# Pool queue: what stands in front of the indirect DMAs of the routing scatter, the row gather and the combine gather

A Trainium2 kernel in raw Bass, reviewed for correctness before it was run.

## The reference

~~~python
import numpy as np
import jax
import jax.numpy as jnp
def _softmax(x, axis=-1):
    return jax.nn.softmax(x, axis=axis)
def _gelu(x):
    return jax.nn.gelu(x, approximate=True)
def _silu(x):
    return jax.nn.silu(x)
def _sigmoid(x):
    return jax.nn.sigmoid(x)
def _layernorm(x, axis=-1, eps=1e-05):
    m = jnp.mean(x, axis=axis, keepdims=True)
    v = jnp.var(x, axis=axis, keepdims=True)
    return (x - m) / jnp.sqrt(v + eps)
def _scatter_add(tgt, idx, src, axis=0):
    return tgt.at[idx].add(src)
def _segment_sum(src, seg, n):
    return jax.ops.segment_sum(src, seg, n)
kernel_name = 'mk_gnn_ffn_d1_gnn_r8_331f6f'
def setup_inputs(seed: int=0):
    np.random.seed(seed)
    _w = jnp.asarray
    def _rec_inputs():
        import jax
        import jax.numpy as jnp
        _gk = jax.random.key(seed)
        x = -8.776e-05 + 1 * jax.random.normal(jax.random.fold_in(_gk, 1), (1250, 512), jnp.float32)
        _s = jax.random.randint(jax.random.fold_in(_gk, 2), (10000,), 0, 1250, jnp.int32)
        _d = jax.random.randint(jax.random.fold_in(_gk, 3), (10000,), 0, 1250, jnp.int32)
        _loop = jnp.arange(1250, dtype=jnp.int32)
        src = jnp.concatenate([_s, _d, _loop])
        dst = jnp.concatenate([_d, _s, _loop])
        _o = jnp.argsort(dst, stable=True)
        src = src[_o]
        dst = dst[_o]
        return (x, src, dst)
    x, src, dst = _rec_inputs()
    def _L0_gnn_setup():
        import jax, jax.numpy as jnp
        import numpy as np
        N = 1250
        D = 512
        H = 4 * D
        E = 20000
        K = 8
        DELTA = D // K
        def _gcn_conv(x, W, b, src, dst, norm, n):
            msgs = x[src] * norm[:, None]
            agg = jax.ops.segment_sum(msgs, dst, num_segments=n)
            return agg @ W + b
        key = jax.random.key(seed)
        k0, k1, k2, k3, k4, k5 = jax.random.split(key, 6)
        x_all = jax.random.normal(k0, (N, D), dtype=jnp.float32)
        edge_index = jax.random.randint(k1, (2, E), 0, N, dtype=jnp.int64)
        s1 = 1.0 / np.sqrt(D)
        s2 = 1.0 / np.sqrt(H)
        W1 = jax.random.uniform(k2, (D, H), jnp.float32, -s1, s1)
        b1 = jnp.zeros((H,), jnp.float32)
        W2 = jax.random.uniform(k3, (H, D), jnp.float32, -s2, s2)
        b2 = jnp.zeros((D,), jnp.float32)
        return {'x_all': x_all, 'max_iter': 10, 'ix': 0, 'edge_index': edge_index, 'aug_loss': 0, 'W1': W1, 'b1': b1, 'W2': W2, 'b2': b2}
    _L0_gnn_all = _L0_gnn_setup()
    _L0_gnn_in = {k: v for k, v in _L0_gnn_all.items() if k in ('W1', 'b1', 'W2', 'b2')}
    del _L0_gnn_all
    def _L0_ffn_setup():
        import jax, jax.numpy as jnp
        import numpy as np
        B, S, D = (8, 512, 512)
        E, K, M = (16, 2, 1024)
        key = jax.random.key(seed)
        ks = jax.random.split(key, 5)
        return {'x': jax.random.normal(ks[0], (B, S, D), dtype=jnp.float32), 'wg': jax.random.normal(ks[1], (D, E), dtype=jnp.float32) * D ** (-0.5), 'w0': jax.random.normal(ks[2], (E, D, M), dtype=jnp.float32) * D ** (-0.5), 'w1': jax.random.normal(ks[3], (E, D, M), dtype=jnp.float32) * D ** (-0.5), 'wo': jax.random.normal(ks[4], (E, M, D), dtype=jnp.float32) * M ** (-0.5)}
    _L0_ffn_all = _L0_ffn_setup()
    _L0_ffn_in = {k: v for k, v in _L0_ffn_all.items() if k in ('wg', 'w0', 'w1', 'wo')}
    del _L0_ffn_all
    return {'x': x, 'src': src, 'dst': dst, 'L0_gnn_W1': _L0_gnn_in['W1'], 'L0_gnn_b1': _L0_gnn_in['b1'], 'L0_gnn_W2': _L0_gnn_in['W2'], 'L0_gnn_b2': _L0_gnn_in['b2'], 'L0_ffn_wg': _L0_ffn_in['wg'], 'L0_ffn_w0': _L0_ffn_in['w0'], 'L0_ffn_w1': _L0_ffn_in['w1'], 'L0_ffn_wo': _L0_ffn_in['wo']}
def reference(x, src, dst, L0_gnn_W1, L0_gnn_b1, L0_gnn_W2, L0_gnn_b2, L0_ffn_wg, L0_ffn_w0, L0_ffn_w1, L0_ffn_wo):
    import jax
    import jax.numpy as jnp
    def _L0_gnn_ref(x_all, max_iter, ix, edge_index, aug_loss, W1, b1, W2, b2):
        import jax, jax.numpy as jnp
        import numpy as np
        N = 1250
        D = 512
        H = 4 * D
        E = 20000
        K = 8
        DELTA = D // K
        def _gcn_conv(x, W, b, src, dst, norm, n):
            msgs = x[src] * norm[:, None]
            agg = jax.ops.segment_sum(msgs, dst, num_segments=n)
            return agg @ W + b
        n = x_all.shape[0]
        loop = jnp.arange(n, dtype=edge_index.dtype)
        src = jnp.concatenate([edge_index[0], loop])
        dst = jnp.concatenate([edge_index[1], loop])
        deg = jax.ops.segment_sum(jnp.ones_like(src, dtype=x_all.dtype), dst, num_segments=n)
        dinv = jnp.where(deg > 0, jax.lax.rsqrt(deg), 0.0)
        norm = dinv[src] * dinv[dst]
        x = _gcn_conv(x_all, W1, b1, src, dst, norm, n)
        z = jax.nn.relu(x)
        z = _gcn_conv(z, W2, b2, src, dst, norm, n)
        zk = z.reshape(n, K, DELTA)
        nrm = jnp.sqrt(jnp.sum(zk * zk, axis=2, keepdims=True))
        zk = zk / jnp.maximum(nrm, 1e-12)
        return zk.reshape(n, D)
    def _L0_ffn_ref(x, wg, w0, w1, wo):
        import jax, jax.numpy as jnp
        import numpy as np
        B, S, D = (8, 512, 512)
        E, K, M = (16, 2, 1024)
        gate_logits = jnp.einsum('bsd,de->bse', x, wg)
        top_vals, top_idx = jax.lax.top_k(gate_logits, K)
        top_w = jax.nn.softmax(top_vals.astype(jnp.float32), axis=-1).astype(x.dtype)
        dense_w = jnp.sum(jax.nn.one_hot(top_idx, E, dtype=x.dtype) * top_w[..., None], axis=-2)
        out = jnp.zeros_like(x)
        for e in range(E):
            h = jax.nn.silu(x @ w0[e]) * (x @ w1[e])
            out = out + dense_w[..., e:e + 1] * (h @ wo[e])
        return out
    edge_index = jnp.stack([src, dst])
    x = x + _L0_gnn_ref(_layernorm(x, axis=-1), 10, 0, edge_index, 0, L0_gnn_W1, L0_gnn_b1, L0_gnn_W2, L0_gnn_b2)
    x = x + _L0_ffn_ref(_layernorm(x, axis=-1)[None], L0_ffn_wg, L0_ffn_w0, L0_ffn_w1, L0_ffn_wo)[0]
    return x
_drawn_inputs = setup_inputs
def setup_inputs(seed=0):
    import zlib
    import numpy as np
    out = dict(_drawn_inputs(seed))
    spreads = {'L0_gnn_b1': (0.0, 0.1), 'L0_gnn_b2': (0.0, 0.1)}
    factors = {}
    for name, (base, spread) in spreads.items():
        noise = np.random.default_rng([zlib.crc32(name.encode()), seed]).standard_normal(out[name].shape)
        drawn = base * np.exp(spread * noise) if base else spread * noise
        out[name] = jnp.asarray(drawn.astype(out[name].dtype))
    for name, factor in factors.items():
        out[name] = (out[name] * factor).astype(out[name].dtype)
    return out
~~~

## The kernel before

This version passed the check below.

Parts that the change does not touch are left out, as marked.

~~~python
from contextlib import ExitStack
import concourse.bass as bass
from concourse import mybir
F32 = mybir.dt.float32
F16 = mybir.dt.float16
I32 = mybir.dt.int32
ALU = mybir.AluOpType
ACT = mybir.ActivationFunctionType
AX_X = mybir.AxisListType.X
P = 128
GROUP = 64
LN_EPS = 1e-5
NORM_EPS = 1e-12
SLOTS = 224
SB = SLOTS - P
NO_NODE = 1300
RING = 4
Y_RING = 3
def gnn_moe_kernel(nc, x, src, dst, W1, b1, W2, b2, wg, w0, w1, wo, out):
    N, D = x.shape
    H = W1.shape[1]
    NE = src.shape[0]
    X, _, M = w0.shape
    NT = -(-N // P)
    NP = NT * P
    LAST = N - (NT - 1) * P
    KT, HT, MT = D // P, H // P, M // P
    G = D // GROUP
    ET = -(-NE // P)
    EB = ET - P
    EFULL = NE // P - P
    EREST = NE - (NE // P) * P
    EC = ET + NT
    BMAX = (2 * N + X * SLOTS) // SLOTS
    NIDX = BMAX + 1
    BPE = -(-N // SLOTS)
    NCH = [(0, 512), (512, 512), (1024, NP - 1024)]
    CCH = [(0, 512), (512, 512), (1024, N - 1024)]
    ZC = 256
    assert NT == 10 and KT == 4 and MT == 8 and 0 < EB <= P and NE > 3 * P
    xn_rows = nc.dram_tensor("xn_rows", [N, D], F32).ap()
    slot_token = nc.dram_tensor("slot_token", [NIDX * SLOTS, 1], I32).ap()
    y_rows = nc.dram_tensor("y_rows", [BMAX * SLOTS, D], F32).ap()
    with ExitStack() as ctx:
        def sb(name, shape, dt=F32):
            return ctx.enter_context(nc.sbuf_tensor(name, shape, dt))
        def sem(name):
            return ctx.enter_context(nc.semaphore(name))
        xt = sb("xt", [P, NT, D])
        xs = sb("xs", [P, NT, D])
        CT = sb("CT", [P, NT, NP])
        aggn = sb("aggn", [P, KT, NP])
        w1big = sb("w1big", [P, KT, H])
        w2big = sb("w2big", [P, HT, D])
        zbig = sb("zbig", [P, HT, ZC])
        xn2 = aggn[:, :, :].rearrange("p k n -> p (k n)").rearrange("p (t d) -> p t d", d=D)
        onehot = zbig[:, :, :].rearrange("p h z -> p (h z)").bitcast(F16)
        OHW = 1408
        assert RING * OHW <= HT * ZC * 2 and N + P <= OHW
        w0s = w1big[:, :, 0:M]
        w1s = w1big[:, :, M:2 * M]
        wos = zbig[:, :, :].rearrange("p h z -> p (h z)").rearrange("p (j d) -> p j d", d=D)
        w2flat = w2big[:, :, :].rearrange("p h d -> p (h d)")
        crow = aggn[:, 0:2, :]
        xT = w2flat[:, 0:KT * SLOTS].rearrange("p (k s) -> p k s", k=KT)
        hT = w2flat[:, 1024:1024 + MT * SLOTS].rearrange("p (m s) -> p m s", m=MT)
        sil = w2flat[:, 3072:3072 + 2 * SLOTS].rearrange("p (m s) -> p m s", m=2)
        grow = w2flat[:, 4096:5120].rearrange("p (a d) -> p a d", a=2)
        ysb = w2flat[:, 5120:6144].rearrange("p (a d) -> p a d", a=2)
        ctflat = CT[:, :, :].rearrange("p k n -> p (k n)")
        zflat = zbig[:, :, :].rearrange("p h z -> p (h z)")
        erow = ctflat[:, 0:4 * P].bitcast(I32).rearrange("p (q e) -> p q e", q=4)
        erowf = ctflat[:, 4 * P:8 * P].rearrange("p (q e) -> p q e", q=4)
        jidx = ctflat[:, 1024:1536].rearrange("p (q j) -> p q j", q=2)
        jval = ctflat[:, 1536:2048].rearrange("p (q j) -> p q j", q=2)
        diag = zflat[:, 0:NP]
        scratch = w2flat[:, 0:5 * D].rearrange("p (a d) -> p a d", a=5)
        xnT = scratch[:, 4, :]
        LW = NT * X
        gate = ctflat[:, 4096:4096 + 12 * LW].rearrange("p (j l) -> p j l", j=12)
        btab = ctflat[0:1, 6144:6144 + 32 * X].rearrange("p (b e) -> p b e", b=32)
        ygath = CT[:, 0:Y_RING, 0:2 * D].rearrange("p r (k d) -> p r k d", k=2)
        iota_n = sb("iota_n", [P, NP], F16)
        ident = sb("ident", [P, P])
        ones = sb("ones", [P, P])
        upper = sb("upper", [P, P])
        ecol = sb("ecol", [P, 2, EC])
        spans = sb("spans", [P, 2, 2])
        rel = sb("rel", [P, 4, NT])
        tlo = sb("tlo", [P, 2, NT])
        span_c = sb("span_c", [P, 4])
        run_table = sb("run_table", [1, 3, 16], I32)
        mv = sb("mv", [P, NT, 2])
        st6 = sb("st6", [P, NT, 6])
        deg = sb("deg", [P, NT])
        small = sb("small", [P, 12, NT])
        dinv = sb("dinv", [P, NT])
        scl = sb("scl", [P, NT])
        dinv_row = sb("dinv_row", [P, NP])
        b1c = sb("b1c", [P, HT])
        b2b = sb("b2b", [P, D])
        wgs = sb("wgs", [P, KT, X])
        nsm = sb("nsm", [P, 8, G])
        c16 = sb("c16", [P, LW])
        valid = sb("valid", [P, NT])
        tok = sb("tok", [P, NT], I32)
        rt = sb("rt", [P, 10, X])
        slotf = sb("slotf", [P, 2, NT])
        sloti = sb("sloti", [P, 2, NT], I32)
        tops = sb("tops", [P, 8, NT])
        bidx = sb("bidx", [1, 32])
        block_expert = sb("block_expert", [1, 34], I32)
        bef = sb("bef", [1, 34])
        zeros_i = sb("zeros_i", [P, 64], I32)
        idx_all = sb("idx_all", [P, 2, NIDX], I32)
        idx_now = sb("idx_now", [P, 2], I32)
        ps = ctx.enter_context(nc.psum_tensor("ps", [P, 8, 512], F32))
        consts = sem("consts")
        edge_pad, x_pad, crow_pad = sem("edge_pad"), sem("x_pad"), sem("crow_pad")
        ld_edge, ld_x, ld_w1, ld_w2, ld_small = (sem(n) for n in ("ld_edge", "ld_x", "ld_w1", "ld_w2", "ld_small"))
        dve = sem("dve")
        edge_rows = sem("edge_rows")
        edge_cols_t = sem("edge_cols_t")
        rel_ready = sem("rel_ready")
        rel_t = sem("rel_t")
        span_ready = sem("span_ready")
        table_t = sem("table_t")
        table_ready = sem("table_ready")
        oh_ready = sem("oh_ready")
        oh_free = sem("oh_free")
        c_built = sem("c_built")
        c_row = sem("c_row")
        c_trans = sem("c_trans")
        ct_done = sem("ct_done")
        root_in = sem("root_in")
        root_out = sem("root_out")
        diag_ready = sem("diag_ready")
        bcast_ready = sem("bcast_ready")
        xs_ready = sem("xs_ready")
        agg_ps = sem("agg_ps")
        agg_done = sem("agg_done")
        z_ps = sem("z_ps")
        z_done = sem("z_done")
        y_ps = sem("y_ps")
        y_done = sem("y_done")
        o_ps = sem("o_ps")
        o_read = sem("o_read")
        sq_out = sem("sq_out")
        xn_done = sem("xn_done")
        xnT_ps = sem("xnT_ps")
        xnT_done = sem("xnT_done")
        gate_ps = sem("gate_ps")
        st_xn = sem("st_xn")
        exp_in = sem("exp_in")
        exp_out = sem("exp_out")
        routes = sem("routes")
        rank_ps = sem("rank_ps")
        slots_ready = sem("slots_ready")
        blocks_ready = sem("blocks_ready")
        list_zero = sem("list_zero")
        list_done = sem("list_done")
        idx_loaded = sem("idx_loaded")
        idx_ready = sem("idx_ready")
        gath_a, gath_b = sem("gath_a"), sem("gath_b")
        g_trans = sem("g_trans")
        xT_done = sem("xT_done")
        ld_w = [sem(f"ld_wp{i}") for i in range(6)]
        wo_used = sem("wo_used")
        gu_ps = sem("gu_ps")
        silu_done = sem("silu_done")
        h_done = sem("h_done")
        yb_ps = sem("yb_ps")
        yb_done = sem("yb_done")
        st_ya, st_yb = sem("st_ya"), sem("st_yb")
        ygat = [sem(f"ygat{i}") for i in range(Y_RING)]
        comb = sem("comb")
        st_out = sem("st_out")
        w_pieces = [
            (w0s[:, :, 0:M // 2], lambda e: w0[bass.ds(e, 1), :, 0:M // 2].rearrange("o (k p) m -> p (o k) m", p=P)),
            (w1s[:, :, 0:M // 2], lambda e: w1[bass.ds(e, 1), :, 0:M // 2].rearrange("o (k p) m -> p (o k) m", p=P)),
            (w0s[:, :, M // 2:M], lambda e: w0[bass.ds(e, 1), :, M // 2:M].rearrange("o (k p) m -> p (o k) m", p=P)),
            (w1s[:, :, M // 2:M], lambda e: w1[bass.ds(e, 1), :, M // 2:M].rearrange("o (k p) m -> p (o k) m", p=P)),
            (wos[:, 0:MT // 2, :], lambda e: wo[bass.ds(e, 1), 0:M // 2, :].rearrange("o (j p) d -> p (o j) d", p=P)),
            (wos[:, MT // 2:MT, :], lambda e: wo[bass.ds(e, 1), M // 2:M, :].rearrange("o (j p) d -> p (o j) d", p=P)),
        ]
        block = ctx.enter_context(nc.Block())
        @block.sync
        def _(sp):
            sp.wait_ge(edge_pad, 1)
            for q, e in ((2, dst), (0, src)):
                sp.dma_start(erow[:, q, :], e[0:P * P].rearrange("(j p) -> j p", p=P)).then_inc(ld_edge, 16)
                sp.dma_start(erow[0:EFULL, q + 1, :],
                             e[P * P:(P + EFULL) * P].rearrange("(j p) -> j p", p=P)).then_inc(ld_edge, 16)
                if EREST:
                    sp.dma_start(erow[EFULL:EFULL + 1, q + 1, 0:EREST],
                                 e[(P + EFULL) * P:NE].rearrange("(a p) -> a p", a=1)).then_inc(ld_edge, 16)
            sp.wait_ge(x_pad, 1)
            sp.dma_start(xt[:, 0:NT - 1, :], x[0:(NT - 1) * P, :].rearrange("(t p) d -> p t d", p=P)).then_inc(ld_x, 16)
            sp.dma_start(xt[0:LAST, NT - 1, :], x[(NT - 1) * P:N, :]).then_inc(ld_x, 16)
            sp.dma_start(b1c[:, :], b1.rearrange("(h p) -> p h", p=P), allow_slow_non_contiguous=True).then_inc(ld_small, 16)
            sp.dma_start(b2b[:, :], b2.rearrange("(a d) -> a d", a=1).broadcast_to([P, D])).then_inc(ld_small, 16)
            sp.dma_start(wgs[:, :, :], wg.rearrange("(k p) e -> p k e", p=P)).then_inc(ld_small, 16)
            sp.dma_start(w1big[:, :, :], W1.rearrange("(k p) h -> p k h", p=P)).then_inc(ld_w1, 16)
            sp.dma_start(w2big[:, :, :], W2.rearrange("(h p) d -> p h d", p=P)).then_inc(ld_w2, 16)
            sp.wait_ge(y_ps, NT)
            for i, (where, what) in enumerate(w_pieces):
                sp.dma_start(where, what(0)).then_inc(ld_w[i], 16)
            for t in range(NT):
                sp.wait_ge(xn_done, t + 1)
                n = P if t < NT - 1 else LAST
                sp.dma_start(xn_rows[t * P:t * P + n, :], xn2[0:n, t, :]).then_inc(st_xn, 16)
            sp.wait_ge(blocks_ready, 1)
            n_blocks = sp.value_load(block_expert[0:1, 33:34], min_val=2, max_val=BMAX)
            with sp.Fori(0, n_blocks - 1) as b:
                e = sp.value_load(block_expert[0:1, bass.ds(b + 1, 1)], min_val=0, max_val=X - 1)
                for i, (where, what) in enumerate(w_pieces):
                    if i == 0:
                        sp.wait_ge(gu_ps, b * MT + MT // 2)
                    if i == 2:
                        sp.wait_ge(gu_ps, b * MT + MT)
                    if i == 4:
                        sp.wait_ge(wo_used, b + 1)
                    if i == 5:
                        sp.wait_ge(yb_ps, b + 1)
                    sp.dma_start(where, what(e)).then_inc(ld_w[i], 16)
            for t in range(NT):
                sp.wait_ge(comb, t + 1)
                n = P if t < NT - 1 else LAST
                sp.dma_start(out[t * P:t * P + n, :], xt[0:n, t, :]).then_inc(st_out, 16)
            sp.wait_ge(st_out, 16 * NT)
        @block.gpsimd
        def _(pool):
            g = nc.gpsimd
            g.memset(erow[:, :, :], NO_NODE).then_inc(edge_pad, 1)
            g.iota(iota_n[:, :], pattern=[[1, NP]], base=0, channel_multiplier=0,
                   allow_small_or_imprecise_dtypes=True).then_inc(consts, 1)
            g.memset(ident[:, :], 0.0).then_inc(consts, 1)
            g.memset(ones[:, :], 1.0).then_inc(consts, 1)
            g.memset(upper[:, :], 1.0).then_inc(consts, 1)
            g.memset(valid[:, :], 1.0).then_inc(consts, 1)
            pool.wait_ge(consts, 5)
            g.affine_select(out=ident[:, :], in_=ident[:, :], compare_op=ALU.not_equal, fill=1.0, base=0,
                            pattern=[[-1, P]], channel_multiplier=1).then_inc(consts, 1)
            g.affine_select(out=upper[:, :], in_=upper[:, :], compare_op=ALU.is_ge, fill=0.0, base=-1,
                            pattern=[[1, P]], channel_multiplier=-1).then_inc(consts, 1)
            g.affine_select(out=valid[:, :], in_=valid[:, :], compare_op=ALU.is_ge, fill=0.0, base=N - 1,
                            pattern=[[-P, NT]], channel_multiplier=-1).then_inc(consts, 1)
            for q in range(2):
                g.iota(ecol[:, q, ET:EC], pattern=[[P, NT]], base=0, channel_multiplier=1,
                       allow_small_or_imprecise_dtypes=True).then_inc(consts, 1)
                g.iota(tlo[:, q, :], pattern=[[P, NT]], base=q * (P - 1), channel_multiplier=0,
                       allow_small_or_imprecise_dtypes=True).then_inc(consts, 1)
                g.iota(jidx[:, q, :], pattern=[[1 - 2 * q, 256]], base=1 if q == 0 else 256, channel_multiplier=0,
                       allow_small_or_imprecise_dtypes=True).then_inc(consts, 1)
            pool.wait_ge(consts, 14)
            for q in range(2):
                g.affine_select(out=ecol[:, q, ET:EC], in_=ecol[:, q, ET:EC], compare_op=ALU.is_ge,
                                fill=float(NO_NODE), base=N - 1, pattern=[[-P, NT]],
                                channel_multiplier=-1).then_inc(consts, 1)
            g.iota(tok[:, :], pattern=[[P, NT]], base=0, channel_multiplier=1).then_inc(consts, 1)
            g.iota(c16[:, :], pattern=[[0, NT], [-1, X]], base=X, channel_multiplier=0,
                   allow_small_or_imprecise_dtypes=True).then_inc(consts, 1)
            g.iota(bidx[:, :], pattern=[[1, 32]], base=0, channel_multiplier=0,
                   allow_small_or_imprecise_dtypes=True).then_inc(consts, 1)
            g.memset(zeros_i[:, :], 0).then_inc(consts, 1)
            pool.wait_ge(consts, 20)
            g.dma_start(slot_token.rearrange("(p j) a -> p (j a)", p=SLOTS // 2), zeros_i[0:SLOTS // 2, 0:2 * NIDX]).then_inc(list_zero, 16)
            pool.wait_ge(list_zero, 16)
            pool.wait_ge(slots_ready, 1)
            for t in range(NT):
                n = P if t < NT - 1 else LAST
                for k in range(2):
                    g.indirect_dma_start(out=slot_token, out_offset=bass.IndirectOffsetOnAxis(ap=sloti[0:n, k, t:t + 1], axis=0),
                                         in_=tok[0:n, t:t + 1], in_offset=None).then_inc(list_done, 16)
            pool.wait_ge(list_done, 16 * 2 * NT)
            by_slot = slot_token.rearrange("(b s) a -> s (b a)", s=SLOTS)
            g.dma_start(idx_all[:, 0, :], by_slot[0:P, :], allow_slow_non_contiguous=True).then_inc(idx_loaded, 16)
            g.dma_start(idx_all[0:SB, 1, :], by_slot[P:SLOTS, :], allow_slow_non_contiguous=True).then_inc(idx_loaded, 16)
            pool.wait_ge(idx_loaded, 32)
            pool.wait_ge(st_xn, 16 * NT)
            pool.wait_ge(blocks_ready, 1)
            n_blocks = pool.value_load(block_expert[0:1, 33:34], min_val=2, max_val=BMAX)
            with pool.Fori(0, n_blocks + 1) as b:
                pool.wait_ge(g_trans, b)
                g.tensor_copy(idx_now[:, 0:1], idx_all[:, 0, bass.ds(b, 1)]).then_inc(idx_ready, 1)
                g.tensor_copy(idx_now[0:SB, 1:2], idx_all[0:SB, 1, bass.ds(b, 1)]).then_inc(idx_ready, 1)
                pool.wait_ge(idx_ready, b * 2 + 2)
                pool.wait_ge(st_xn, 16 * NT)
                g.indirect_dma_start(out=grow[:, 0, :], out_offset=None, in_=xn_rows,
                                     in_offset=bass.IndirectOffsetOnAxis(ap=idx_now[:, 0:1], axis=0)).then_inc(gath_a, 16)
                g.indirect_dma_start(out=grow[0:SB, 1, :], out_offset=None, in_=xn_rows,
                                     in_offset=bass.IndirectOffsetOnAxis(ap=idx_now[0:SB, 1:2], axis=0)).then_inc(gath_b, 16)
            pool.wait_ge(st_ya, n_blocks * 16)
            pool.wait_ge(st_yb, n_blocks * 16)
            pool.wait_ge(slots_ready, 1)
            for t in range(NT):
                n = P if t < NT - 1 else LAST
                if t >= Y_RING:
                    pool.wait_ge(comb, t - Y_RING + 1)
                for k in range(2):
                    g.indirect_dma_start(out=ygath[0:n, t % Y_RING, k, :], out_offset=None, in_=y_rows,
                                         in_offset=bass.IndirectOffsetOnAxis(ap=sloti[0:n, k, t:t + 1], axis=0)
                                         ).then_inc(ygat[t % Y_RING], 16)
        @block.scalar
        def _(act):
            s = nc.scalar
            def root(n, where):
                act.wait_ge(root_in, n)
                s.activation(where, where, ACT.Sqrt).then_inc(root_out, 1)
            def c_tile(t, par):
                act.wait_ge(c_built, t + 1)
                if not isinstance(t, int) or t >= 2:
                    act.wait_ge(c_trans, t * 3 - 3)
                s.activation(crow[:, par, 0:N], ps[:, 3 * par:3 * par + 3, :].rearrange("p a n -> p (a n)")[:, 0:N],
                             ACT.Copy, accum_out=deg[:, bass.ds(t, 1)]).then_inc(c_row, 1)
            def c_cols(t):
                for q, n in enumerate((4, 4, 2)):
                    act.wait_ge(c_trans, t * 3 + q + 1)
                    s.activation(CT[:, 4 * q:4 * q + n, bass.ds(t * P, P)],
                                 ps[:, 6 + q % 2, 0:n * P].rearrange("p (a n) -> p a n", a=n), ACT.Copy).then_inc(ct_done, 1)
            act.wait_ge(crow_pad, 1)
            c_tile(0, 0)
            c_tile(1, 1)
            c_cols(0)
            with act.Fori(0, NT // 2 - 1) as i:
                c_tile(i * 2 + 2, 0)
                c_cols(i * 2 + 1)
                c_tile(i * 2 + 3, 1)
                c_cols(i * 2 + 2)
            c_cols(NT - 1)
            root(1, small[:, 0, :])
            root(2, small[:, 4, :])
            act.wait_ge(ld_small, 48)
            n = 0
            for c in range(NP // ZC):
                for h in range(HT):
                    act.wait_ge(z_ps, n + 1)
                    s.activation(zbig[:, h, :], ps[:, n % 4, 0:ZC], ACT.Relu, bias=b1c[:, h:h + 1]).then_inc(z_done, 1)
                    n += 1
            for t in range(NT):
                act.wait_ge(o_read, t + 1)
                s.activation(scratch[:, 2 + t % 2, :], scratch[:, t % 2, :], ACT.Square).then_inc(sq_out, 1)
                root(3 + 2 * t, nsm[:, 1, :])
                root(4 + 2 * t, small[:, 8, t:t + 1])
            act.wait_ge(exp_in, 1)
            s.activation(tops[:, 3, :], tops[:, 2, :], ACT.Exp).then_inc(exp_out, 1)
            act.wait_ge(blocks_ready, 1)
            n_blocks = act.value_load(block_expert[0:1, 33:34], min_val=2, max_val=BMAX)
            def take_xT(b):
                act.wait_ge(g_trans, b + 1)
                s.activation(xT[:, :, 0:P], ps[:, 0, :].rearrange("p (k n) -> p k n", k=KT), ACT.Copy).then_inc(xT_done, 1)
            take_xT(0)
            with act.Fori(0, n_blocks) as b:
                for m in range(MT):
                    act.wait_ge(gu_ps, b * MT + m + 1)
                    s.activation(sil[:, m % 2, :], ps[:, 2 + m % 2, 0:SLOTS], ACT.Silu).then_inc(silu_done, 1)
                take_xT(b + 1)
                act.wait_ge(yb_ps, b + 1)
                act.wait_ge(st_ya, b * 16)
                s.activation(ysb[:, 0, :], ps[:, 6, :], ACT.Copy).then_inc(yb_done, 1)
                act.wait_ge(yb_done, b * 2 + 2)
                act.dma_start(y_rows[bass.ds(b * SLOTS, P), :], ysb[:, 0, :]).then_inc(st_ya, 16)
                act.dma_start(y_rows[bass.ds(b * SLOTS + P, SB), :], ysb[0:SB, 1, :]).then_inc(st_yb, 16)
        @block.vector
        def _(v):
            V = nc.vector
            steps = [0]
            def then(ins):
                steps[0] += 1
                ins.then_inc(dve, 1)
                v.wait_ge(dve, steps[0])
            roots = [0]
            def rsqrt(rows, value):
                V.tensor_copy(rows[0], value).then_inc(root_in, 1)
                roots[0] += 1
                v.wait_ge(root_out, roots[0])
                then(V.reciprocal(rows[2], rows[0]))
                newton(rows, value)
            def newton(rows, value):
                then(V.tensor_tensor(rows[1], rows[2], rows[2], ALU.mult))
                then(V.tensor_tensor(rows[3], rows[1], value, ALU.mult))
                then(V.tensor_scalar(rows[1], rows[3], -0.5, 1.5, ALU.mult, ALU.add))
                then(V.tensor_tensor(rows[0], rows[2], rows[1], ALU.mult))
            V.memset(xt[:, NT - 1, :], 0.0).then_inc(x_pad, 1)
            V.memset(crow[:, 0, N:NP], 0.0)
            V.memset(crow[:, 1, N:NP], 0.0).then_inc(crow_pad, 1)
            V.memset(st6[:, :, :], 0.0).then_inc(h_done, 2)
            V.memset(run_table[0:1, :, :], 0).then_inc(oh_free, RING - 1)
            v.wait_ge(ld_edge, 16 * (6 if EREST else 4))
            V.tensor_copy(erowf, erow[:, :, :]).then_inc(edge_rows, 1)
            v.wait_ge(edge_rows, 1)
            for q in range(2):
                V.tensor_reduce(spans[:, 0, q:q + 1], erowf[:, 2 + q, :], AX_X, ALU.min)
                then(V.tensor_reduce(spans[:, 1, q:q + 1], erowf[:, 2 + q, :], AX_X, ALU.max))
            v.wait_ge(consts, 20)
            for q in range(2):
                V.tensor_scalar(rel[:, q, :], tlo[:, 1, :], spans[:, 0, q:q + 1], None, ALU.is_ge)
                then(V.tensor_scalar(rel[:, 2 + q, :], tlo[:, 0, :], spans[:, 1, q:q + 1], None, ALU.is_le))
            V.tensor_tensor(rel[:, 0:2, :], rel[:, 0:2, :], rel[:, 2:4, :], ALU.mult).then_inc(rel_ready, 1)
            v.wait_ge(edge_cols_t, 1)
            V.tensor_copy(ecol[:, 0, 0:ET], ps[:, 0, 0:ET])
            then(V.tensor_copy(ecol[:, 1, 0:ET], ps[:, 0, 2 * P:2 * P + ET]))
            v.wait_ge(rel_t, 1)
            for q in range(2):
                then(V.tensor_tensor(jval[0:NT, q, 0:ET], ps[0:NT, 1, 0:ET], jidx[0:NT, q, 0:ET], ALU.mult))
                then(V.tensor_reduce(span_c[0:NT, q:q + 1], jval[0:NT, q, 0:ET], AX_X, ALU.max))
            then(V.tensor_scalar(span_c[0:NT, 1:2], span_c[0:NT, 1:2], -1.0, 256.0, ALU.mult, ALU.add))
            then(V.tensor_scalar(span_c[0:NT, 1:2], span_c[0:NT, 1:2], float(ET - 2), None, ALU.min))
            then(V.tensor_scalar(span_c[0:NT, 2:3], span_c[0:NT, 1:2], 2.0, None, ALU.add))
            then(V.tensor_tensor(span_c[0:NT, 0:1], span_c[0:NT, 0:1], span_c[0:NT, 2:3], ALU.max))
            V.tensor_tensor(span_c[0:NT, 2:3], span_c[0:NT, 0:1], span_c[0:NT, 1:2], ALU.subtract).then_inc(span_ready, 1)
            v.wait_ge(table_t, 1)
            V.tensor_copy(run_table[0:1, :, 0:NT], ps[0:1, 1, 0:48].rearrange("p (a n) -> p a n", a=3)[:, :, 0:NT]).then_inc(table_ready, 1)
            v.wait_ge(table_ready, 1)
            def one_hots(col, n, t):
                v.wait_ge(oh_free, n + 1)
                g = n + t
                dst_lo = t * P
                o = g % RING * OHW
                V.tensor_scalar(onehot[:, bass.ds(o, N)], iota_n[:, 0:N], ecol[:, 0, bass.ds(col, 1)], None, ALU.is_equal)
# ... lines 421 to 441 left out
            then(V.tensor_copy(dinv[:, :], small[:, 4, :]))
            then(V.tensor_tensor(scl[:, :], dinv[:, :], small[:, 0, :], ALU.mult))
            for t in range(NT):
                V.tensor_scalar(xs[:, t, :], xt[:, t, :], mv[:, t, 0:1], scl[:, t:t + 1], ALU.subtract,
                                ALU.mult).then_inc(xs_ready, 1)
            for t in range(NT):
                V.tensor_scalar(diag[:, t * P:(t + 1) * P], ident[:, :], dinv[:, t:t + 1], None,
                                ALU.mult).then_inc(diag_ready, 1)
            v.wait_ge(bcast_ready, 1)
            then(V.tensor_copy(dinv_row[:, :], ps[:, 0:3, :].rearrange("p a n -> p (a n)")[:, 0:NP]))
            n = 0
            for m in range(KT):
                for lo, w in NCH:
                    v.wait_ge(agg_ps, n + 1)
                    V.tensor_tensor(aggn[:, m, lo:lo + w], ps[:, 3 + n % 4, 0:w], dinv_row[:, lo:lo + w],
                                    ALU.mult).then_inc(agg_done, 1)
                    n += 1
            for t in range(NT):
                v.wait_ge(y_ps, t + 1)
                V.tensor_scalar(xs[:, t, :], ps[:, 4 + t % 2, :], dinv[:, t:t + 1], None, ALU.mult).then_inc(y_done, 1)
            v.wait_ge(ld_small, 48)
            for t in range(NT):
                z, sq = scratch[:, t % 2, :], scratch[:, 2 + t % 2, :]
                v.wait_ge(o_ps, t + 1)
                V.scalar_tensor_tensor(z, ps[:, t % 3, :], dinv[:, t:t + 1], b2b[:, :], ALU.mult, ALU.add).then_inc(o_read, 1)
                v.wait_ge(sq_out, t + 1)
                then(V.tensor_reduce(nsm[:, 0, :], sq.rearrange("p (g f) -> p g f", g=G), AX_X, ALU.add))
# ... lines 469 to 475 left out
                then(V.tensor_tensor(z.rearrange("p (g f) -> p g f", g=G), z.rearrange("p (g f) -> p g f", g=G),
                                     nsm[:, 5, :].unsqueeze(2).broadcast_to([P, G, GROUP]), ALU.mult))
                then(V.tensor_tensor(xt[:, t, :], xt[:, t, :], z, ALU.add))
                then(V.bn_stats(st6[:, t, :], xt[:, t, :]))
# ... lines 480 to 482 left out
                V.tensor_scalar(xn2[:, t, :], xt[:, t, :], mv[:, t, 0:1], small[:, 8, t:t + 1], ALU.subtract,
                                ALU.mult).then_inc(xn_done, 1)
                v.wait_ge(xnT_ps, t + 1)
                V.tensor_copy(xnT, ps[:, 3 + t % 2, :]).then_inc(xnT_done, 1)
# ... lines 487 to 491 left out
            for k in range(2):
                then(V.tensor_reduce(tops[:, k, :], g3(k), AX_X, ALU.max))
                then(V.tensor_tensor(g3(2), g3(k), over(tops[:, k, :]), ALU.is_equal))
                then(V.tensor_tensor(g3(3), g3(2), c3, ALU.mult))
                then(V.tensor_reduce(tops[:, 7, :], g3(3), AX_X, ALU.max))
                then(V.tensor_tensor(g3(4 + k), c3, over(tops[:, 7, :]), ALU.is_equal))
                if k == 0:
                    then(V.scalar_tensor_tensor(gate[:, 1, :], gate[:, 4, :], -3.0e38, gate[:, 0, :], ALU.mult, ALU.add))
            V.tensor_tensor(tops[:, 2, :], tops[:, 1, :], tops[:, 0, :], ALU.subtract).then_inc(exp_in, 1)
            then(V.tensor_tensor(gate[:, 6, :], gate[:, 4, :], gate[:, 5, :], ALU.add))
            V.tensor_tensor(g3(7), g3(6), over(valid[:, :]), ALU.mult).then_inc(routes, 1)
            v.wait_ge(exp_out, 1)
            then(V.tensor_scalar(tops[:, 4, :], tops[:, 3, :], 1.0, None, ALU.add))
            then(V.reciprocal(tops[:, 5, :], tops[:, 4, :]))
            then(V.tensor_tensor(tops[:, 6, :], tops[:, 5, :], tops[:, 3, :], ALU.mult))
            v.wait_ge(rank_ps, 1)
            then(V.tensor_copy(gate[:, 8, :], ps[:, 7, 0:LW]))
# ... lines 509 to 524 left out
            then(V.tensor_tensor(rt[:, 6, :], ends, rt[:, 2, :], ALU.subtract))
            then(V.tensor_scalar(rt[:, 7, :], rt[:, 6, :], float(SLOTS), None, ALU.mult))
            then(V.tensor_tensor(g3(10), g3(9), rt[:, 7, :].unsqueeze(1).broadcast_to([P, NT, X]), ALU.add))
            for k in range(2):
                then(V.tensor_tensor(g3(11), g3(10), g3(4 + k), ALU.mult))
                then(V.tensor_reduce(slotf[:, k, :], g3(11), AX_X, ALU.add))
            V.tensor_copy(sloti[:, :, :], slotf[:, :, :]).then_inc(slots_ready, 1)
            bt = btab
            then(V.tensor_tensor(bt, bidx[0:1, :].unsqueeze(2).broadcast_to([1, 32, X]),
# ... lines 534 to 540 left out
            n_blocks = v.value_load(block_expert[0:1, 33:34], min_val=2, max_val=BMAX)
            def take_xT(b):
                v.wait_ge(g_trans, b + 1)
                V.tensor_copy(xT[:, :, P:SLOTS], ps[:, 1, 0:KT * SB].rearrange("p (k n) -> p k n", k=KT)).then_inc(xT_done, 1)
            take_xT(0)
            with v.Fori(0, n_blocks) as b:
                for m in range(MT):
                    v.wait_ge(silu_done, b * MT + m + 1)
                    V.tensor_tensor(hT[:, m, :], ps[:, 4 + m % 2, 0:SLOTS], sil[:, m % 2, :], ALU.mult).then_inc(h_done, 1)
                take_xT(b + 1)
                v.wait_ge(yb_ps, b + 1)
                v.wait_ge(st_yb, b * 16)
                V.tensor_copy(ysb[0:SB, 1, :], ps[0:SB, 7, :]).then_inc(yb_done, 1)
            for t in range(NT):
                n = P if t < NT - 1 else LAST
                v.wait_ge(ygat[t % Y_RING], 32 * (t // Y_RING + 1))
                then(V.scalar_tensor_tensor(xt[0:n, t, :], ygath[0:n, t % Y_RING, 0, :], tops[0:n, 5, t:t + 1],
                                            xt[0:n, t, :], ALU.mult, ALU.add))
                V.scalar_tensor_tensor(xt[0:n, t, :], ygath[0:n, t % Y_RING, 1, :], tops[0:n, 6, t:t + 1],
                                       xt[0:n, t, :], ALU.mult, ALU.add).then_inc(comb, 1)
        @block.tensor
        def _(pe):
            T = nc.tensor
# ... lines 564 to 576 left out
            pe.wait_ge(table_ready, 1)
            def count_edges(par, g, start, stop):
                pe.wait_ge(oh_ready, g + 1)
                o = g % RING * OHW
# ... lines 581 to 583 left out
                last.then_inc(c_built if stop else oh_free, 1)
            def build(t, par):
                count = pe.value_load(run_table[0:1, 1, bass.ds(t, 1)], min_val=2, max_val=ET)
                base = pe.value_load(run_table[0:1, 2, bass.ds(t, 1)], min_val=0, max_val=(NT - 1) * ET)
# ... lines 588 to 592 left out
                count_edges(par, base + t + count, False, True)
            def turn(t, par):
                pe.wait_ge(c_row, t + 1)
                for q, n in enumerate((4, 4, 2)):
# ... lines 597 to 611 left out
            for q, (lo, w) in enumerate(NCH):
                last = T.matmul(ps[:, q, 0:w], ones[:, :], diag[:, lo:lo + w], start=True, stop=True)
            last.then_inc(bcast_ready, 1)
            pe.wait_ge(ct_done, 3 * NT)
# ... lines 616 to 630 left out
            for c in range(NP // ZC):
# ... lines 632 to 640 left out
                for a in range(ZC // P):
# ... lines 642 to 647 left out
                    last.then_inc(y_ps, 1)
            def gate_tile(t):
                pe.wait_ge(xn_done, t + 1)
                if t >= 1:
# ... lines 652 to 673 left out
            T.matmul(ps[:, 6, 0:LW], upper[:, :], gate[:, 7, :], start=True, stop=True)
            T.matmul(ps[:, 7, 0:LW], ones[:, :], gate[:, 7, :], start=True, stop=True).then_inc(rank_ps, 1)
            def turn_rows(b):
                pe.wait_ge(gath_a, b * 16 + 16)
                pe.wait_ge(gath_b, b * 16 + 16)
# ... lines 679 to 709 left out
INPUTS = ["x", "src", "dst", "L0_gnn_W1", "L0_gnn_b1", "L0_gnn_W2", "L0_gnn_b2",
          "L0_ffn_wg", "L0_ffn_w0", "L0_ffn_w1", "L0_ffn_wo"]
def kernel(**inputs):
# ... lines 713 to 717 left out
    for name in INPUTS:
        a = np.ascontiguousarray(inputs[name])
        arrays[f"in_{name}"] = a
        args.append(nc.dram_tensor(f"in_{name}", a.shape, mybir.dt.from_np(a.dtype), kind="ExternalInput").ap())
    out = nc.dram_tensor("out", arrays["in_x"].shape, F32, kind="ExternalOutput").ap()
# ... lines 723 to 726 left out
~~~

## The change

The change puts a tiny GpSimd instruction, `hold()`, in front of each group of indirect DMAs on the Pool queue: the token-list scatter, the per-block gather of normalised rows and the final gather of expert outputs. `hold()` multiplies one column of `ones` by itself into a new `[P, 1]` tensor `held`. It takes the place of a semaphore wait at each of the three spots, so that an engine instruction rather than a repeated wait separates the preceding waits from descriptor generation.

~~~diff
--- before.py
+++ after.py
@@ -112,8 +112,9 @@
         block_expert = sb("block_expert", [1, 34], I32)
         bef = sb("bef", [1, 34])
         zeros_i = sb("zeros_i", [P, 64], I32)
         idx_all = sb("idx_all", [P, 2, NIDX], I32)
+        held = sb("held", [P, 1])
         idx_now = sb("idx_now", [P, 2], I32)
         ps = ctx.enter_context(nc.psum_tensor("ps", [P, 8, 512], F32))
         consts = sem("consts")
         edge_pad, x_pad, crow_pad = sem("edge_pad"), sem("x_pad"), sem("crow_pad")
@@ -263,11 +264,13 @@
             g.iota(bidx[:, :], pattern=[[1, 32]], base=0, channel_multiplier=0,
                    allow_small_or_imprecise_dtypes=True).then_inc(consts, 1)
             g.memset(zeros_i[:, :], 0).then_inc(consts, 1)
             pool.wait_ge(consts, 20)
+            def hold():
+                g.tensor_tensor(held[:, :], ones[:, 0:1], ones[:, 0:1], ALU.mult)
             g.dma_start(slot_token.rearrange("(p j) a -> p (j a)", p=SLOTS // 2), zeros_i[0:SLOTS // 2, 0:2 * NIDX]).then_inc(list_zero, 16)
             pool.wait_ge(list_zero, 16)
-            pool.wait_ge(slots_ready, 1)
+            hold()
             for t in range(NT):
                 n = P if t < NT - 1 else LAST
                 for k in range(2):
                     g.indirect_dma_start(out=slot_token, out_offset=bass.IndirectOffsetOnAxis(ap=sloti[0:n, k, t:t + 1], axis=0),
@@ -284,16 +287,16 @@
                 pool.wait_ge(g_trans, b)
                 g.tensor_copy(idx_now[:, 0:1], idx_all[:, 0, bass.ds(b, 1)]).then_inc(idx_ready, 1)
                 g.tensor_copy(idx_now[0:SB, 1:2], idx_all[0:SB, 1, bass.ds(b, 1)]).then_inc(idx_ready, 1)
                 pool.wait_ge(idx_ready, b * 2 + 2)
-                pool.wait_ge(st_xn, 16 * NT)
+                hold()
                 g.indirect_dma_start(out=grow[:, 0, :], out_offset=None, in_=xn_rows,
                                      in_offset=bass.IndirectOffsetOnAxis(ap=idx_now[:, 0:1], axis=0)).then_inc(gath_a, 16)
                 g.indirect_dma_start(out=grow[0:SB, 1, :], out_offset=None, in_=xn_rows,
                                      in_offset=bass.IndirectOffsetOnAxis(ap=idx_now[0:SB, 1:2], axis=0)).then_inc(gath_b, 16)
             pool.wait_ge(st_ya, n_blocks * 16)
             pool.wait_ge(st_yb, n_blocks * 16)
-            pool.wait_ge(slots_ready, 1)
+            hold()
             for t in range(NT):
                 n = P if t < NT - 1 else LAST
                 if t >= Y_RING:
                     pool.wait_ge(comb, t - Y_RING + 1)
~~~

## The check

The check is the build for the chip, then a run in the instruction-level simulator with its race detector on. The run must end, and the outputs must be finite and agree with the reference within bounds. The ways it can end:

A. it passes
B. a data race: two accesses to the same memory (SBUF, PSUM or DRAM) that nothing orders, a PSUM bank conflict among them
C. a semaphore race: a wait that different increments can meet, or an increment or clear that is not ordered with a wait and can change what the wait sees
D. deadlock or hang: instructions wait on each other for ever, whether the build finds the cycle, the simulator stops, or the run times out
E. NaN or inf turns up in an output or on the way
F. wrong values: finite, but they differ from the reference by more than the check allows
G. a read of memory that was never written or still holds another tile's data, or an access out of bounds
H. the build refuses the kernel: no space, an operand or instruction that the hardware rules do not allow, or a check of the builder such as low-precision accumulation
I. the chip stops the program with an error

## The review, before the run

Three waits leave the Pool stream and `hold()` takes each place. `hold()` waits on nothing and increments nothing. It reads `ones`, a constant, and writes `held`, which nobody reads. It can delay Pool by one short instruction, but it cannot order Pool after another engine. Each removed wait must therefore be covered by something else.

**Row gather, `pool.wait_ge(st_xn, 16 * NT)` inside the Fori.** The same wait stands before the loop, and `st_xn` only grows, so this one was redundant. `idx_now` is still guarded by `pool.wait_ge(idx_ready, b * 2 + 2)`: two increments per trip, so trip b needs 2b+2. Reuse of `grow` and `idx_now` is held by `pool.wait_ge(g_trans, b)`. Safe.

**Combine gather, the last `pool.wait_ge(slots_ready, 1)`.** Pool has by then passed `pool.wait_ge(blocks_ready, 1)`. Vector writes `sloti` ahead of the block-table chain that fills `block_expert`. `st_ya` and `st_yb` at `n_blocks * 16` also come after that. Covered.

**List scatter, the first `pool.wait_ge(slots_ready, 1)`.** This is the place that deserves the least trust.
- The scatters read their row numbers from `sloti[0:n, k, t:t + 1]`.
- The only visible writer is Vector's `V.tensor_copy(sloti[:, :, :], slotf[:, :, :]).then_inc(slots_ready, 1)`. It comes after both GCN convolutions, the gate, the top-2 choice and the rank matmuls.
- Before the scatter Pool now waits only on `consts` (5, 14, 20) and `list_zero` (16). Pool's own instructions raise `consts`, and Pool's own zero-fill DMA raises `list_zero`. Neither depends on Vector.
- The waits on `st_xn` and `blocks_ready` stand after the scatters and after `list_done`, too late to help.

So Pool reaches the scatter after about 20 constant instructions and one small DMA, while the graph phase is only starting. `sloti` is its own `sb(...)` allocation and nothing initialises it. All 20 indirect DMAs take never-written int32 words as destination rows.

`slot_token` has NIDX * SLOTS rows. BMAX = (2500 + 16*224) // 224 = 27, so NIDX = 28 and there are 6272 rows. NaN pattern such as 0x7fc00000, read as int32, is about 2.1 billion, far outside. No bounds argument is passed. The first scatter should therefore stop on an uninitialised index or an out-of-range row.

If the simulator tolerated that index, Vector's later write to `sloti` would be unordered with Pool's read, which is a data race. Past that, `slot_token` would keep zeros and every block would gather token 0, giving wrong values. The read comes first in time, and no earlier `sloti` write exists to conflict with it, so the bad read should be reported before the race.

**Checked and found safe.**
- `ones` is written by Pool's memset and covered by `pool.wait_ge(consts, 20)`. The 14 and 20 totals are unchanged, since `hold()` adds no increment.
- Across the trips of the gather loop, repeated writes of `held` are ordered by `pool.wait_ge(idx_ready, b * 2 + 2)`, whose increments stand behind the previous trip's `hold()` on the Pool queue. Nothing reads them.
- The `hold()` operands are SBUF fp32 `[128, 1]`, with no PSUM on GpSimd.
- Space: the large tensors take 194,560 bytes per partition and all tensors roughly 212,000. The Trainium skill's SBUF page leaves about 208 KiB (212,992) usable, so 4 more bytes should fit, though tightly.
- No deadlock follows: removing waits cannot block Pool, and `list_done` still counts 16 * 20 if the scatters complete.
- `slots_ready` now has an increment and no wait, which is harmless in itself.

Chances: A 2%, B 31%, C 1%, D 1%, E 1%, F 4%, G 57%, H 2%, I 1%.

Forecast: G

## The result

The version read memory that it had not written, or went out of bounds.

~~~text
RuntimeError: Attempt to read data for sbuf tensor sloti (id: 39) accessed memory that's uninitialized
~~~

## The repair

A later version passed the same check. Against the failing version:

~~~diff
--- before.py
+++ after.py
@@ -107,19 +107,19 @@
         rt = sb("rt", [P, 10, X])
         slotf = sb("slotf", [P, 2, NT])
         sloti = sb("sloti", [P, 2, NT], I32)
         tops = sb("tops", [P, 8, NT])
         bidx = sb("bidx", [1, 32])
         block_expert = sb("block_expert", [1, 34], I32)
         bef = sb("bef", [1, 34])
         zeros_i = sb("zeros_i", [P, 64], I32)
         idx_all = sb("idx_all", [P, 2, NIDX], I32)
-        held = sb("held", [P, 1])
+        held = sb("held", [P, 2])
         idx_now = sb("idx_now", [P, 2], I32)
         ps = ctx.enter_context(nc.psum_tensor("ps", [P, 8, 512], F32))
         consts = sem("consts")
         edge_pad, x_pad, crow_pad = sem("edge_pad"), sem("x_pad"), sem("crow_pad")
         ld_edge, ld_x, ld_w1, ld_w2, ld_small = (sem(n) for n in ("ld_edge", "ld_x", "ld_w1", "ld_w2", "ld_small"))
         dve = sem("dve")
         edge_rows = sem("edge_rows")
         edge_cols_t = sem("edge_cols_t")
         rel_ready = sem("rel_ready")
@@ -259,49 +259,49 @@
                                 fill=float(NO_NODE), base=N - 1, pattern=[[-P, NT]],
                                 channel_multiplier=-1).then_inc(consts, 1)
             g.iota(tok[:, :], pattern=[[P, NT]], base=0, channel_multiplier=1).then_inc(consts, 1)
             g.iota(c16[:, :], pattern=[[0, NT], [-1, X]], base=X, channel_multiplier=0,
                    allow_small_or_imprecise_dtypes=True).then_inc(consts, 1)
             g.iota(bidx[:, :], pattern=[[1, 32]], base=0, channel_multiplier=0,
                    allow_small_or_imprecise_dtypes=True).then_inc(consts, 1)
             g.memset(zeros_i[:, :], 0).then_inc(consts, 1)
             pool.wait_ge(consts, 20)
-            def hold():
-                g.tensor_tensor(held[:, :], ones[:, 0:1], ones[:, 0:1], ALU.mult)
+            def hold(c):
+                g.tensor_tensor(held[:, c:c + 1], ones[:, 0:1], ones[:, 0:1], ALU.mult)
             g.dma_start(slot_token.rearrange("(p j) a -> p (j a)", p=SLOTS // 2), zeros_i[0:SLOTS // 2, 0:2 * NIDX]).then_inc(list_zero, 16)
             pool.wait_ge(list_zero, 16)
-            hold()
+            pool.wait_ge(slots_ready, 1)
             for t in range(NT):
                 n = P if t < NT - 1 else LAST
                 for k in range(2):
                     g.indirect_dma_start(out=slot_token, out_offset=bass.IndirectOffsetOnAxis(ap=sloti[0:n, k, t:t + 1], axis=0),
                                          in_=tok[0:n, t:t + 1], in_offset=None).then_inc(list_done, 16)
             pool.wait_ge(list_done, 16 * 2 * NT)
             by_slot = slot_token.rearrange("(b s) a -> s (b a)", s=SLOTS)
             g.dma_start(idx_all[:, 0, :], by_slot[0:P, :], allow_slow_non_contiguous=True).then_inc(idx_loaded, 16)
             g.dma_start(idx_all[0:SB, 1, :], by_slot[P:SLOTS, :], allow_slow_non_contiguous=True).then_inc(idx_loaded, 16)
             pool.wait_ge(idx_loaded, 32)
             pool.wait_ge(st_xn, 16 * NT)
             pool.wait_ge(blocks_ready, 1)
             n_blocks = pool.value_load(block_expert[0:1, 33:34], min_val=2, max_val=BMAX)
             with pool.Fori(0, n_blocks + 1) as b:
                 pool.wait_ge(g_trans, b)
                 g.tensor_copy(idx_now[:, 0:1], idx_all[:, 0, bass.ds(b, 1)]).then_inc(idx_ready, 1)
                 g.tensor_copy(idx_now[0:SB, 1:2], idx_all[0:SB, 1, bass.ds(b, 1)]).then_inc(idx_ready, 1)
                 pool.wait_ge(idx_ready, b * 2 + 2)
-                hold()
+                hold(0)
                 g.indirect_dma_start(out=grow[:, 0, :], out_offset=None, in_=xn_rows,
                                      in_offset=bass.IndirectOffsetOnAxis(ap=idx_now[:, 0:1], axis=0)).then_inc(gath_a, 16)
                 g.indirect_dma_start(out=grow[0:SB, 1, :], out_offset=None, in_=xn_rows,
                                      in_offset=bass.IndirectOffsetOnAxis(ap=idx_now[0:SB, 1:2], axis=0)).then_inc(gath_b, 16)
             pool.wait_ge(st_ya, n_blocks * 16)
             pool.wait_ge(st_yb, n_blocks * 16)
-            hold()
+            hold(1)
             for t in range(NT):
                 n = P if t < NT - 1 else LAST
                 if t >= Y_RING:
                     pool.wait_ge(comb, t - Y_RING + 1)
                 for k in range(2):
                     g.indirect_dma_start(out=ygath[0:n, t % Y_RING, k, :], out_offset=None, in_=y_rows,
                                          in_offset=bass.IndirectOffsetOnAxis(ap=sloti[0:n, k, t:t + 1], axis=0)
                                          ).then_inc(ygat[t % Y_RING], 16)
         @block.scalar
~~~

## Which parts matter

Each of these was run through the same check:

- only the part of the repair at lines 116 to 116 (from `held = sb("held", [P, 1])`) of the failing version: was refused by the build ("AssertionError: tensor_tensor free size mismatch: AP[0] has 2 elements per partition, AP[1] has 1 elements per partition /   line 726, in kernel: gnn_moe_kernel(nc, *args, out) /   line 232, in gnn_moe_kernel: @block.gpsimd")
- the repair without its part at lines 116 to 116 (from `held = sb("held", [P, 1])`) of the failing version: was refused by the build ("IndexError: slice (Some(1), Some(2), None) for dimension 1 is out of range [0, 1] for [128, 1] /   line 726, in kernel: gnn_moe_kernel(nc, *args, out) /   line 232, in gnn_moe_kernel: @block.gpsimd")
- the repair without its part at lines 268 to 272 (from `def hold():`) of the failing version: was refused by the build ("AssertionError: tensor_tensor free size mismatch: AP[0] has 2 elements per partition, AP[1] has 1 elements per partition /   line 726, in kernel: gnn_moe_kernel(nc, *args, out) /   line 232, in gnn_moe_kernel: @block.gpsimd")

## Why

The fault is the replacement of `pool.wait_ge(slots_ready, 1)` by `hold()` in front of the token-list scatter. The 20 scatters there (NT = 10 tiles, two choices each) take their destination rows from `sloti[0:n, k, t:t + 1]`. The one visible writer of `sloti` is on the Vector queue: `V.tensor_copy(sloti[:, :, :], slotf[:, :, :]).then_inc(slots_ready, 1)`. That increment was the signal the Pool queue waited for.

`hold()` carries no signal. It multiplies a column of `ones` by itself into `held`, waits for no other engine and increments nothing.

The waits left in front of the scatter come down to `pool.wait_ge(consts, 20)` and `pool.wait_ge(list_zero, 16)`. Pool's constant instructions raise the first, and Pool's own zero-fill DMA raises the second. The later waits on `list_done`, `st_xn` and `blocks_ready` stand behind the scatters.

Vector itself stops at `v.wait_ge(consts, 20)` near its beginning. After that it still has the run table, both convolutions, the normalisation, the gate and the rank matmuls to go through before it writes `sloti`. In that time Pool has only a zero fill and one tiny multiply left. Pool arrives first and reads a tensor that nothing has written. The tool says so by name: "Attempt to read data for sbuf tensor sloti (id: 39) accessed memory that's uninitialized".

The message names the tensor and not the instruction. In Pool's code order the scatter is the first reader of `sloti`. The other visible reader, the combine gather, stands behind `st_ya` and `st_yb`, so it cannot be the one that failed first.

In the repair, the line that removes the fault is `pool.wait_ge(slots_ready, 1)` in place of the first `hold()`. It is a cure. The increment it waits for is attached to the write of `sloti`, and the count of 1 matches that one increment.

The other two spots keep `hold` and no restored wait, and the repaired version passes. The row gather is still covered by the `st_xn` wait before the loop. The combine gather is on the same Pool queue, behind the restored wait.

The rest of the repair is the second column of `held`, the parameter `c`, and the calls `hold(0)` and `hold(1)`. By the code, none of it bears on `sloti`.

The runs of parts do not isolate the wait. All three were refused by the build. Two failed on a free size mismatch, where a two-column `held[:, :]` met the one-column `ones[:, 0:1]`. The remaining one failed on a slice out of range, with column 1 of a one-column `held`. They show only that the width of `held` and the new `hold(c)` must change together. The part at lines 268 to 272 also holds the restored wait, so no run separates the wait from the signature.

For the read of `sloti` alone, the code asks only that the wait be put back at the scatter (not run by itself). The evidence does not settle whether the single shared column of `held` would have drawn a later complaint. The repaired version still writes column 0 on every trip of the gather loop and passes.

## On a chip

The missing order is real on a chip too: the Trainium skill's page "Trainium Architecture — The Big Picture" states that engines run in parallel and synchronise only through semaphores, so Pool would take whatever bytes lie in `sloti` as destination rows. Tokens could be written to wrong rows of `slot_token`. What would occur is not shown by anything above.

## The review in hindsight

The review was right in letter and in place. The deciding step was to ask who raises each semaphore still standing before the scatter: "Neither depends on Vector." It then set aside the race by noting that no earlier write of `sloti` exists to conflict with the read. That separates G from B, and the message bears it out.

One point was right, but only one of its two grounds can be checked in the printed code. The combine gather was called "Covered" because Vector writes `sloti` before the chain that leads to `blocks_ready`, and the line that raises `blocks_ready` is among those left out. The other ground, `st_ya` and `st_yb`, is printed: the stores that raise them stand behind `act.wait_ge(yb_done, b * 2 + 2)`, which needs Vector's own increment of that trip, later on Vector's queue than the write of `sloti`. The passing version does not test this argument, since the restored wait earlier on the Pool queue covers the gather by itself.

The review also called the repeated writes of `held` across the loop trips safe. The repair gave the two remaining spots a column each, and no run shows whether that was needed. Repeats of column 0 across loop trips do pass.

## What to carry to other kernels

When a wait is removed as redundant, find an earlier wait on the same queue that already implies it, and judge each removed copy separately. Here the copies in the gather loop and before the combine gather could go, while the first wait on `slots_ready` was the only one that ordered Pool's scatters behind Vector's write. An instruction put in a wait's place does not order its queue behind another engine unless it waits on a semaphore itself. For each wait that remains, ask which engine raises it: semaphores raised by the queue's own work say nothing about another engine's data unless that work itself waited for that engine.
